# Earlier start of the first two slots' second-layer weights: SP fetch order and gate, and the place of slot 0's W2 split on ScalarE and VectorE

A Trainium2 kernel in raw Bass, reviewed for correctness before it was run.

## The reference

~~~python
import numpy as np
import jax
import jax.numpy as jnp
def _softmax(x, axis=-1):
    return jax.nn.softmax(x, axis=axis)
def _gelu(x):
    return jax.nn.gelu(x, approximate=True)
def _silu(x):
    return jax.nn.silu(x)
def _sigmoid(x):
    return jax.nn.sigmoid(x)
def _layernorm(x, axis=-1, eps=1e-05):
    m = jnp.mean(x, axis=axis, keepdims=True)
    v = jnp.var(x, axis=axis, keepdims=True)
    return (x - m) / jnp.sqrt(v + eps)
def _scatter_add(tgt, idx, src, axis=0):
    return tgt.at[idx].add(src)
def _segment_sum(src, seg, n):
    return jax.ops.segment_sum(src, seg, n)
kernel_name = 'mk_cond_seq_d2_seqx_r4_0108dc'
def setup_inputs(seed: int=0):
    np.random.seed(seed)
    _w = jnp.asarray
    def _rec_inputs():
        import jax
        import jax.numpy as jnp
        _rk = jax.random.key(seed)
        x = -0.0002928 + 1 * jax.random.normal(jax.random.fold_in(_rk, 1), (8, 256, 256), jnp.float32)
        _lenS = 256 - jax.random.randint(jax.random.fold_in(_rk, 7), (8,), 0, max(1, 256 // 4) + 1, jnp.int32)
        _lenS2 = 256 - jax.random.randint(jax.random.fold_in(_rk, 8), (8,), 0, max(1, 256 // 4) + 1, jnp.int32)
        itok_B_6_14 = jax.random.randint(jax.random.fold_in(_rk, 11), (8,), 6, 15, jnp.int32)
        condB_dt = jax.random.uniform(jax.random.fold_in(_rk, 12), (8,), jnp.float32, 0.0, 0.981965)
        return (x, itok_B_6_14, condB_dt)
    x, itok_B_6_14, condB_dt = _rec_inputs()
    def _L0_cond_setup():
        import jax, jax.numpy as jnp
        import numpy as np
        D = 256
        E = 8
        FF = 1024
        TOPK = 2
        S = 32
        SE = 64
        SH = 128
        B, T = (2, 512)
        def _forward(x, subject_ids, ln_g, ln_b, subj_emb, hyp_w1, hyp_b1, hyp_w2, hyp_b2, sty_w1, sty_b1, sty_w2, sty_b2, router_w, exp_w1, exp_b1, exp_w2, exp_b2):
            mu = x.mean(-1, keepdims=True)
            var = x.var(-1, keepdims=True)
            h = (x - mu) * jax.lax.rsqrt(var + 1e-05) * ln_g + ln_b
            m_t = h.mean(1, keepdims=True)
            v_t = h.var(1, keepdims=True)
            h_norm = (h - m_t) * jax.lax.rsqrt(v_t + 1e-08)
            se = subj_emb[subject_ids]
            hyp = jax.nn.relu(se @ hyp_w1 + hyp_b1) @ hyp_w2 + hyp_b2
            sty = jax.nn.relu(hyp @ sty_w1 + sty_b1) @ sty_w2 + sty_b2
            gamma, beta = jnp.split(sty, 2, axis=-1)
            gamma = jax.nn.softplus(gamma) + 1e-08
            h = h_norm * gamma[:, None, :] + beta[:, None, :]
            h_flat = h.reshape(-1, D)
            probs = jax.nn.softmax(h_flat @ router_w, axis=-1)
            gates, idx = jax.lax.top_k(probs, TOPK)
            gates = gates / gates.sum(-1, keepdims=True)
            N = h_flat.shape[0]
            combine = jnp.zeros((N, E), h_flat.dtype).at[jnp.arange(N)[:, None], idx].add(gates)
            hid = jax.nn.relu(jnp.einsum('nd,edf->nef', h_flat, exp_w1) + exp_b1)
            eout = jnp.einsum('nef,efd->ned', hid, exp_w2) + exp_b2
            y = jnp.einsum('ned,ne->nd', eout, combine)
            return x + y.reshape(x.shape)
        key = jax.random.key(seed)
        ks = jax.random.split(key, 16)
        n = lambda k, sh, s=0.02: jax.random.normal(k, sh, dtype=jnp.float32) * s
        return {'x': jax.random.normal(ks[0], (B, T, D), dtype=jnp.float32), 'subject_ids': jax.random.randint(ks[1], (B,), 0, S), 'ln_g': jnp.ones((D,), jnp.float32), 'ln_b': jnp.zeros((D,), jnp.float32), 'subj_emb': n(ks[2], (S, SE)), 'hyp_w1': n(ks[3], (SE, SH), 1.0 / np.sqrt(SE)), 'hyp_b1': jnp.zeros((SH,), jnp.float32), 'hyp_w2': n(ks[4], (SH, SH), 1.0 / np.sqrt(SH)), 'hyp_b2': jnp.zeros((SH,), jnp.float32), 'sty_w1': n(ks[5], (SH, SH // 2), 1.0 / np.sqrt(SH)), 'sty_b1': jnp.zeros((SH // 2,), jnp.float32), 'sty_w2': n(ks[6], (SH // 2, 2 * D), 1.0 / np.sqrt(SH // 2)), 'sty_b2': jnp.zeros((2 * D,), jnp.float32), 'router_w': n(ks[7], (D, E), 1.0 / np.sqrt(D)), 'exp_w1': n(ks[8], (E, D, FF), 1.0 / np.sqrt(D)), 'exp_b1': jnp.zeros((E, FF), jnp.float32), 'exp_w2': n(ks[9], (E, FF, D), 1.0 / np.sqrt(FF)), 'exp_b2': jnp.zeros((E, D), jnp.float32)}
    _L0_cond_all = _L0_cond_setup()
    _L0_cond_in = {k: v for k, v in _L0_cond_all.items() if k in ('ln_g', 'ln_b', 'subj_emb', 'hyp_w1', 'hyp_b1', 'hyp_w2', 'hyp_b2', 'sty_w1', 'sty_b1', 'sty_w2', 'sty_b2', 'router_w', 'exp_w1', 'exp_b1', 'exp_w2', 'exp_b2')}
    del _L0_cond_all
    def _L1_cond_setup():
        import jax, jax.numpy as jnp
        import numpy as np
        B, NX, NY = (16, 256, 256)
        def _grad(f, axis):
            fm = jnp.moveaxis(f, axis, -1)
            g = (jnp.roll(fm, -1, -1) - jnp.roll(fm, 1, -1)) * 0.5
            g0 = (-3.0 * fm[..., 0] + 4.0 * fm[..., 1] - fm[..., 2]) * 0.5
            gN = (3.0 * fm[..., -1] - 4.0 * fm[..., -2] + fm[..., -3]) * 0.5
            g = g.at[..., 0].set(g0).at[..., -1].set(gN)
            return jnp.moveaxis(g, -1, axis)
        def _grad2(f, axis):
            fm = jnp.moveaxis(f, axis, -1)
            g = jnp.roll(fm, -1, -1) - 2.0 * fm + jnp.roll(fm, 1, -1)
            g0 = 2.0 * fm[..., 0] - 5.0 * fm[..., 1] + 4.0 * fm[..., 2] - fm[..., 3]
            gN = 2.0 * fm[..., -1] - 5.0 * fm[..., -2] + 4.0 * fm[..., -3] - fm[..., -4]
            g = g.at[..., 0].set(g0).at[..., -1].set(gN)
            return jnp.moveaxis(g, -1, axis)
        key = jax.random.key(seed)
        k1, k2, k3, k4 = jax.random.split(key, 4)
        f = jax.random.uniform(k1, (B, NX, NY), dtype=jnp.float32)
        A_grid = jax.random.normal(k2, (2, NX, NY), dtype=jnp.float32)
        B_grid = jax.random.uniform(k3, (3, NX, NY), dtype=jnp.float32)
        dt = jax.random.uniform(k4, (B,), dtype=jnp.float32)
        return {'f': f, 'A_grid': A_grid, 'B_grid': B_grid, 'dt': dt}
    _L1_cond_all = _L1_cond_setup()
    _L1_cond_in = {k: v for k, v in _L1_cond_all.items() if k in ('A_grid', 'B_grid')}
    del _L1_cond_all
    return {'x': x, 'itok_B_6_14': itok_B_6_14, 'condB_dt': condB_dt, 'L0_cond_ln_g': _L0_cond_in['ln_g'], 'L0_cond_ln_b': _L0_cond_in['ln_b'], 'L0_cond_subj_emb': _L0_cond_in['subj_emb'], 'L0_cond_hyp_w1': _L0_cond_in['hyp_w1'], 'L0_cond_hyp_b1': _L0_cond_in['hyp_b1'], 'L0_cond_hyp_w2': _L0_cond_in['hyp_w2'], 'L0_cond_hyp_b2': _L0_cond_in['hyp_b2'], 'L0_cond_sty_w1': _L0_cond_in['sty_w1'], 'L0_cond_sty_b1': _L0_cond_in['sty_b1'], 'L0_cond_sty_w2': _L0_cond_in['sty_w2'], 'L0_cond_sty_b2': _L0_cond_in['sty_b2'], 'L0_cond_router_w': _L0_cond_in['router_w'], 'L0_cond_exp_w1': _L0_cond_in['exp_w1'], 'L0_cond_exp_b1': _L0_cond_in['exp_b1'], 'L0_cond_exp_w2': _L0_cond_in['exp_w2'], 'L0_cond_exp_b2': _L0_cond_in['exp_b2'], 'L1_cond_A_grid': _L1_cond_in['A_grid'], 'L1_cond_B_grid': _L1_cond_in['B_grid']}
def reference(x, itok_B_6_14, condB_dt, L0_cond_ln_g, L0_cond_ln_b, L0_cond_subj_emb, L0_cond_hyp_w1, L0_cond_hyp_b1, L0_cond_hyp_w2, L0_cond_hyp_b2, L0_cond_sty_w1, L0_cond_sty_b1, L0_cond_sty_w2, L0_cond_sty_b2, L0_cond_router_w, L0_cond_exp_w1, L0_cond_exp_b1, L0_cond_exp_w2, L0_cond_exp_b2, L1_cond_A_grid, L1_cond_B_grid):
    import jax
    import jax.numpy as jnp
    def _L0_cond_ref(x, subject_ids, ln_g, ln_b, subj_emb, hyp_w1, hyp_b1, hyp_w2, hyp_b2, sty_w1, sty_b1, sty_w2, sty_b2, router_w, exp_w1, exp_b1, exp_w2, exp_b2):
        import jax, jax.numpy as jnp
        import numpy as np
        D = 256
        E = 8
        FF = 1024
        TOPK = 2
        S = 32
        SE = 64
        SH = 128
        B, T = (2, 512)
        def _forward(x, subject_ids, ln_g, ln_b, subj_emb, hyp_w1, hyp_b1, hyp_w2, hyp_b2, sty_w1, sty_b1, sty_w2, sty_b2, router_w, exp_w1, exp_b1, exp_w2, exp_b2):
            mu = x.mean(-1, keepdims=True)
            var = x.var(-1, keepdims=True)
            h = (x - mu) * jax.lax.rsqrt(var + 1e-05) * ln_g + ln_b
            m_t = h.mean(1, keepdims=True)
            v_t = h.var(1, keepdims=True)
            h_norm = (h - m_t) * jax.lax.rsqrt(v_t + 1e-08)
            se = subj_emb[subject_ids]
            hyp = jax.nn.relu(se @ hyp_w1 + hyp_b1) @ hyp_w2 + hyp_b2
            sty = jax.nn.relu(hyp @ sty_w1 + sty_b1) @ sty_w2 + sty_b2
            gamma, beta = jnp.split(sty, 2, axis=-1)
            gamma = jax.nn.softplus(gamma) + 1e-08
            h = h_norm * gamma[:, None, :] + beta[:, None, :]
            h_flat = h.reshape(-1, D)
            probs = jax.nn.softmax(h_flat @ router_w, axis=-1)
            gates, idx = jax.lax.top_k(probs, TOPK)
            gates = gates / gates.sum(-1, keepdims=True)
            N = h_flat.shape[0]
            combine = jnp.zeros((N, E), h_flat.dtype).at[jnp.arange(N)[:, None], idx].add(gates)
            hid = jax.nn.relu(jnp.einsum('nd,edf->nef', h_flat, exp_w1) + exp_b1)
            eout = jnp.einsum('nef,efd->ned', hid, exp_w2) + exp_b2
            y = jnp.einsum('ned,ne->nd', eout, combine)
            return x + y.reshape(x.shape)
        return _forward(x, subject_ids, ln_g, ln_b, subj_emb, hyp_w1, hyp_b1, hyp_w2, hyp_b2, sty_w1, sty_b1, sty_w2, sty_b2, router_w, exp_w1, exp_b1, exp_w2, exp_b2)
    def _L1_cond_ref(f, A_grid, B_grid, dt):
        import jax, jax.numpy as jnp
        import numpy as np
        B, NX, NY = (16, 256, 256)
        def _grad(f, axis):
            fm = jnp.moveaxis(f, axis, -1)
            g = (jnp.roll(fm, -1, -1) - jnp.roll(fm, 1, -1)) * 0.5
            g0 = (-3.0 * fm[..., 0] + 4.0 * fm[..., 1] - fm[..., 2]) * 0.5
            gN = (3.0 * fm[..., -1] - 4.0 * fm[..., -2] + fm[..., -3]) * 0.5
            g = g.at[..., 0].set(g0).at[..., -1].set(gN)
            return jnp.moveaxis(g, -1, axis)
        def _grad2(f, axis):
            fm = jnp.moveaxis(f, axis, -1)
            g = jnp.roll(fm, -1, -1) - 2.0 * fm + jnp.roll(fm, 1, -1)
            g0 = 2.0 * fm[..., 0] - 5.0 * fm[..., 1] + 4.0 * fm[..., 2] - fm[..., 3]
            gN = 2.0 * fm[..., -1] - 5.0 * fm[..., -2] + 4.0 * fm[..., -3] - fm[..., -4]
            g = g.at[..., 0].set(g0).at[..., -1].set(gN)
            return jnp.moveaxis(g, -1, axis)
        Af = A_grid[None] * f[:, None]
        Bf = B_grid[None] * f[:, None]
        gradv_Af = _grad(Af[:, 0], 1) + _grad(Af[:, 1], 2)
        gradvv_Bf = _grad2(Bf[:, 0], 1) + _grad2(Bf[:, 1], 2) + _grad(_grad(Bf[:, 2], 2), 1) + _grad(_grad(Bf[:, 2], 1), 2)
        df = -gradv_Af + gradvv_Bf * 0.5
        f_new = f + df * dt[:, None, None]
        return jnp.maximum(f_new, 0.0)
    x = _L0_cond_ref(x, itok_B_6_14, L0_cond_ln_g, L0_cond_ln_b, L0_cond_subj_emb, L0_cond_hyp_w1, L0_cond_hyp_b1, L0_cond_hyp_w2, L0_cond_hyp_b2, L0_cond_sty_w1, L0_cond_sty_b1, L0_cond_sty_w2, L0_cond_sty_b2, L0_cond_router_w, L0_cond_exp_w1, L0_cond_exp_b1, L0_cond_exp_w2, L0_cond_exp_b2)
    x = _L1_cond_ref(x, L1_cond_A_grid, L1_cond_B_grid, condB_dt)
    return x
_drawn_inputs = setup_inputs
def setup_inputs(seed=0):
    import zlib
    import numpy as np
    out = dict(_drawn_inputs(seed))
    spreads = {'L0_cond_ln_g': (1.0, 0.2),
     'L0_cond_ln_b': (0.0, 0.1),
     'L0_cond_hyp_b1': (0.0, 0.1),
     'L0_cond_hyp_b2': (0.0, 0.1),
     'L0_cond_sty_b1': (0.0, 0.1),
     'L0_cond_sty_b2': (0.0, 0.1),
     'L0_cond_exp_b1': (0.0, 0.1),
     'L0_cond_exp_b2': (0.0, 0.1)}
    factors = {}
    for name, (base, spread) in spreads.items():
        noise = np.random.default_rng([zlib.crc32(name.encode()), seed]).standard_normal(out[name].shape)
        drawn = base * np.exp(spread * noise) if base else spread * noise
        out[name] = jnp.asarray(drawn.astype(out[name].dtype))
    for name, factor in factors.items():
        out[name] = (out[name] * factor).astype(out[name].dtype)
    return out
~~~

## The kernel before

This version passed the check below.

Parts that the change does not touch are left out, as marked.

~~~python
from contextlib import ExitStack
import numpy as np
import concourse.bass as bass
from concourse import mybir
ALU = mybir.AluOpType
ACT = mybir.ActivationFunctionType
F32 = mybir.dt.float32
F32R = mybir.dt.float32r
BF16 = mybir.dt.bfloat16
I32 = mybir.dt.int32
AX_X = mybir.AxisListType.X
P = 128
NB, T, D = 8, 256, 256
N = NB * T
NJ = N // P
KD = D // P
E, FF, TOPK = 8, 1024, 2
S_SUB, SE, SH = 32, 64, 128
FB = FF // P
ST = 256
TB = ST // P
NS = N * TOPK // ST + E - 1
NC = NS * TB
BANKS = FB // 2
EMPTY = 8192.0
C_IDENT = 0
C_PART = C_IDENT + P
C_BEFORE = C_PART + 2
C_EXPERT = C_BEFORE + P
C_SLOT = C_EXPERT + NJ * E
C_FRONT = C_SLOT + NS * E
C_D1 = C_FRONT
C_D2 = C_D1 + KD * T
C_EDGE = C_D2 + KD * T
C_ALL = C_EDGE + 24
# ... lines 36 to 45 left out
def constants():
# ... lines 47 to 50 left out
    c[:, C_EXPERT:C_EXPERT + NJ * E] = np.tile(np.arange(E), NJ)
# ... lines 52 to 63 left out
SMALL = {}
# ... lines 65 to 69 left out
SMALL_ALL = sum(v[1] for v in SMALL.values())
def pack(inputs):
    out = np.zeros((P, SMALL_ALL), np.float32)
    for name, (rows, cols, at) in SMALL.items():
        a = np.asarray(inputs["L0_cond_" + name])
        if name == "router_w":
            a = a.reshape(KD, P, E).transpose(1, 0, 2)
        elif a.ndim == 1 and cols > 1:
            a = a.reshape(cols, P).T
        out[:rows, at:at + cols] = a.reshape(rows, cols)
    return out
def moe_then_stencil(nc, x, ids, dt, exp_w1, exp_b1, exp_w2, exp_b2, a_grid, b_grid, small, consts, out):
    h_rows = nc.dram_tensor("h_rows", (N, D), F32, kind="Internal").ap()
    y_rows = nc.dram_tensor("y_rows", (TOPK * N, D), F32, kind="Internal").ap()
    ctx = ExitStack()
    with ctx:
        def sb(name, shape, dt_=F32):
            return ctx.enter_context(nc.sbuf_tensor(name, shape, dt_))
        def sem(name):
            return ctx.enter_context(nc.semaphore(name))
        psum = ctx.enter_context(nc.psum_tensor("psum", [P, 8, 512], F32))
# ... lines 91 to 97 left out
        src_i = sb("src_i", [P, NC + TB], I32)
        e_idx = sb("e_idx", [1, NS], I32)
        ones8 = sb("ones8", [P, E])
        b2_all = sb("b2_all", [P, E, D])
# ... lines 102 to 108 left out
        with ExitStack() as phase:
            def own(name, shape, dt_=F32):
                return phase.enter_context(nc.sbuf_tensor(name, shape, dt_))
# ... lines 112 to 121 left out
            dst_cur = own("dst_cur", [P, 2, TB], I32)
        w1_raw = [raw_a[:, i, :] for i in range(2)]
        w2_raw = [raw_b[:, i, :] for i in range(2)]
        with ExitStack() as phase:
            def own(name, shape, dt_=F32):
                return phase.enter_context(nc.sbuf_tensor(name, shape, dt_))
# ... lines 128 to 205 left out
        with ExitStack() as phase:
            def own(name, shape, dt_=F32):
                return phase.enter_context(nc.sbuf_tensor(name, shape, dt_))
# ... lines 209 to 243 left out
        e_ok = sem("e_ok")
        w1_in = [sem(f"w1_in{i}") for i in range(2)]
        w2_in = [sem(f"w2_in{i}") for i in range(2)]
        w1_hi, w1_lo, w2_hi, w2_lo = sem("w1_hi"), sem("w1_lo"), sem("w2_hi"), sem("w2_lo")
        h_hi, h_lo = sem("h_hi"), sem("h_lo")
# ... lines 249 to 254 left out
        src_ok, dst_ok = sem("src_ok"), sem("dst_ok")
        rows_in = [sem(f"rows_in{i}") for i in range(2)]
        y_out = [sem(f"y_out{i}") for i in range(2)]
        y_in = [[sem(f"y{c}_in{i}") for i in range(2)] for c in range(TOPK)]
        t_f, t_u2, t_p, t_q = (sem(n) for n in ("t_f", "t_u2", "t_p", "t_q"))
        t_u1, t_s, t_gf, t_mm, t_relu = (sem(n) for n in ("t_u1", "t_s", "t_gf", "t_mm", "t_relu"))
        t_keep, t_fd = sem("t_keep"), sem("t_fd")
        out_dma = [sem(f"out_dma{i}") for i in range(2)]
        grids_ok = sem("grids_ok")
        x_tok = x.rearrange("b (q p) d -> p (b q) d", p=P)
        out_tok = out.rearrange("b (q p) d -> p (b q) d", p=P)
        h_rows_tok = h_rows.rearrange("(j p) d -> p j d", p=P)
        y_rows_tok = y_rows.rearrange("(c j p) d -> c p j d", c=TOPK, p=P)
        w1_of = exp_w1.rearrange("e (k p) f -> p e k f", p=P)
        w2_of = exp_w2.rearrange("e (p b) d -> p e (b d)", b=FB)
        block = ctx.enter_context(nc.Block())
        NPAIR = NB // 2
        LOOP = range(1, (NS - 1) // 2)
        assert NS % 2 == 1
        STYLE = {0: range(5)}
        CHUNK = 8
        LATE = 3
        def rows_taken(b):
            return (htok_ok, b + 1) if b < LATE else (htok_late, b + 1 - LATE)
        @block.sync
        def _(sp):
            for i in range(4):
                sp.dma_start(x_sb[:, 4 * i:4 * i + 4, :], x_tok[:, 4 * i:4 * i + 4, :]).then_inc(x_in[i], 16)
            for b in range(NB):
                sp.wait_ge(*rows_taken(b))
                for j in range(2 * b, 2 * b + 2):
                    sp.dma_start(h_rows_tok[:, j, :].rearrange("p (k n) -> p k n", k=KD),
                                 h_tok[:, j, :, 0:P]).then_inc(hrows_out, 16)
            def weights(s, par):
                e = sp.value_load(e_idx[0:1, bass.DynSlice(s, 1)], min_val=0, max_val=E - 1)
                sp.wait_ge(w1_hi, s - 1)
                sp.wait_ge(w1_lo, s - 1)
                sp.dma_start(w1_raw[par].rearrange("p (k f) -> p k f", k=KD),
                             w1_of[:, bass.DynSlice(e, 1), :, :].rearrange("p e k f -> p (e k) f")
                             ).then_inc(w1_in[par], 16)
                sp.wait_ge(w2_hi, s - 1)
                sp.wait_ge(w2_lo, s - 1)
                sp.dma_start(w2_raw[par], w2_of[:, bass.DynSlice(e, 1), :].rearrange("p e n -> p (e n)")
                             ).then_inc(w2_in[par], 16)
            sp.wait_ge(e_ok, 1)
            sp.wait_ge(back_t, NB)
            def fetch(layer, s, par):
                e = sp.value_load(e_idx[0:1, s:s + 1], min_val=0, max_val=E - 1)
                if layer == 1:
                    sp.dma_start(w1_raw[par].rearrange("p (k f) -> p k f", k=KD),
                                 w1_of[:, bass.DynSlice(e, 1), :, :].rearrange("p e k f -> p (e k) f")
                                 ).then_inc(w1_in[par], 16)
                else:
                    sp.dma_start(w2_raw[par], w2_of[:, bass.DynSlice(e, 1), :].rearrange("p e n -> p (e n)")
                                 ).then_inc(w2_in[par], 16)
            fetch(1, 0, 0)
            fetch(1, 1, 1)
            sp.wait_ge(rows_in[0], 32)
            fetch(2, 0, 0)
            fetch(2, 1, 1)
            with sp.Fori(1, LOOP.stop) as m:
                for par in range(2):
                    weights(2 * m + par, par)
            weights(NS - 1, 0)
            sp.wait_ge(l2_done, NS)
            for par in range(2):
                sp.wait_ge(y_out[par], 32 * ((NS + 1 - par) // 2))
            for g in range(NPAIR):
                if g >= 2:
                    sp.wait_ge(t_f, g - 1)
                for c, buf in enumerate((Y1, Y2)):
                    sp.dma_start(buf[g % 2].rearrange("p (j d) -> p j d", j=4),
                                 y_rows_tok[c, :, 4 * g:4 * g + 4, :]).then_inc(y_in[c][g % 2], 16)
            for g in range(NPAIR):
                sp.wait_ge(t_relu, g + 1)
                sp.dma_start(out_tok[:, 4 * g:4 * g + 4, :],
                             OUT[g % 2].rearrange("p (j d) -> p j d", j=4)).then_inc(out_dma[g % 2], 16)
            for par in range(2):
                sp.wait_ge(out_dma[par], 16 * (NPAIR // 2))
            sp.wait_ge(hrows_out, 16 * NJ)
        @block.scalar
        def _(act):
            def load(dst, src, s):
                act.dma_start(dst, src).then_inc(s, 16)
            load(id_i[:, :], ids.rearrange("(a b) -> a b", a=1).partition_broadcast(S_SUB), sty_in)
            load(cst[:, 0:C_BEFORE], consts[:, 0:C_BEFORE], ident_in)
            load(small_sb[:, :], small, sty_in)
            load(cst[:, C_BEFORE:C_FRONT], consts[:, C_BEFORE:C_FRONT], cst_in)
            act.wait_ge(half_set, 1)
            act.activation(warm[:, :], half[:, :], ACT.Copy)
            def style(i):
                act.wait_ge(sty_pe, i + 1)
                if i == 0:
                    last = act.activation(se_t[:, :], banks[1][0:SE, 0:NB], ACT.Copy)
                elif i == 1:
                    last = act.activation(hy1[:, :], banks[1][:, 8:8 + NB], ACT.Relu, bias=hb1[:, 0:1])
                elif i == 2:
                    last = act.activation(hy2[:, :], banks[1][:, 16:16 + NB], ACT.Identity, bias=hb2[:, 0:1])
                elif i == 3:
                    last = act.activation(sy1[:, :], banks[1][0:SH // 2, 24:24 + NB], ACT.Relu, bias=sbi1[:, 0:1])
                else:
                    for c in range(4):
                        last = act.activation(sty[:, c, :], banks[1][:, 32 + 8 * c:40 + 8 * c], ACT.Identity,
                                              bias=sbi2[:, c:c + 1])
                last.then_inc(sty_act, 1)
            def front(b):
# ... lines 361 to 371 left out
            def rows(b):
                act.wait_ge(back_t, b + 1)
                at = 6 if b % 2 == 0 else 2
                act.activation(h_tok[:, 2 * b:2 * b + 2, :, :],
                               psum[:, at:at + 2, 0:KD * (P + E)].rearrange("p j (k n) -> p j k n", k=KD),
# ... lines 377 to 387 left out
                    act.wait_ge(sty_act, 5)
                    act.activation(gabs[:, :, :], sty[:, 0:KD, :], ACT.Abs).then_inc(sty_act, 1)
                    act.wait_ge(sty_act, 6)
                    act.activation(gexp[:, :, :], gabs[:, :, :], ACT.Exp, scale=-1.0).then_inc(sty_act, 1)
                    act.wait_ge(sty_act, 7)
                    act.activation(gln[:, :, :], gexp[:, :, :], ACT.Ln, bias=ones8[:, 0:1]).then_inc(sty_act, 1)
                if 0 <= i - 4 < LATE:
                    rows(i - 4)
                if i == 4:
                    load(cst[:, C_FRONT:C_ALL], consts[:, C_FRONT:C_ALL], grid_in)
                    load(b1_all[:, :, :], exp_b1.rearrange("e (p b) -> p e b", b=FB), exp_in)
                    load(b2_all[:, :, :], exp_b2.rearrange("(a e) d -> a e d", a=1).partition_broadcast(P), exp_in)
                    load(grid[:, 0:2, :, :], a_grid.rearrange("g (q p) d -> p g q d", p=P), grid_in)
                    load(grid[:, 2:5, :, :], b_grid.rearrange("g (q p) d -> p g q d", p=P), grid_in)
                    load(dt_b[:, :], dt.rearrange("(a b) -> a b", a=1).partition_broadcast(P), grid_in)
            act.wait_ge(gap_ok, 1)
            act.activation(e2[:, :], gap[:, :], ACT.Exp).then_inc(e2_ok, 1)
            act.wait_ge(ohcol_ok, 1)
            act.activation(tok[:, 0, :, :], oh_col[:, :, :], ACT.Copy,
                           scale=cst[:, C_PART + 1:C_PART + 2]).then_inc(tok0_ok, 1)
            def split_w1(s, par, landed, first=False):
                act.wait_ge(w1_in[par], landed)
                if not first:
                    act.wait_ge(l1_done, BANKS * (s - 1))
                act.activation(w_split[:, 0, par, 0, :].rearrange("p (k b f) -> p k b f", k=KD, b=FB),
                               w1_raw[par].rearrange("p (k f b) -> p k b f", k=KD, b=FB),
                               ACT.Copy).then_inc(w1_hi, 1)
            def split_w2(s, par, landed, first=False):
                act.wait_ge(w2_in[par], landed)
                if not first:
                    act.wait_ge(l2_done, s - 1)
                act.activation(w_split[:, 1, par, 0, :], w2_raw[par], ACT.Copy).then_inc(w2_hi, 1)
            def split_h(s, par, first=False, bank=6):
                act.wait_ge(tr_done, s + 1)
                if not first:
                    act.wait_ge(l1_done, BANKS * (s - 1))
                act.activation(slot_h[:, par, 0, :, :], banks[bank].rearrange("p (k n) -> p k n", k=KD),
                               ACT.Copy).then_inc(h_hi, 1)
            def step(s, par, landed, begin=BANKS, last_slot=False):
                e = act.value_load(e_idx[0:1, bass.DynSlice(s, 1)], min_val=0, max_val=E - 1)
                act.activation(b1_cur[:, par, :],
                               b1_all[:, bass.DynSlice(e, 1), :].rearrange("p e b -> p (e b)"),
                               ACT.Copy).then_inc(b1_ok, 1)
                act.wait_ge(b1_ok, s + 1)
                if not last_slot and begin > 0:
                    split_w1(s + 1, 1 - par, landed + 16 * par)
                for bank in range(BANKS):
                    act.wait_ge(l1_done, BANKS * s + bank + 1)
                    if begin > 0 or bank >= 2:
                        act.wait_ge(hid_lo, BANKS * s + bank - 1)
                    for i in range(2):
                        blk = 2 * bank + i
                        last = act.activation(relu[:, bank % 2, i, :], banks[bank][:, ST * i:ST * i + ST],
                                              ACT.Relu, bias=b1_cur[:, par, blk:blk + 1])
                    last.then_inc(relu_ok, 1)
                    if begin == 0 and bank == 3:
                        split_w2(s, par, landed, first=True)
                if not last_slot and begin > 0:
                    split_h(s + 1, 1 - par)
                if begin > 0:
                    split_w2(s, par, landed, first=begin < 2)
            act.wait_ge(exp_in, 32)
            act.wait_ge(e_ok, 1)
            split_w1(0, 0, 16, first=True)
            split_w1(1, 1, 16, first=True)
            split_h(0, 0, first=True)
            split_h(1, 1, first=True, bank=7)
            step(0, 0, 16, begin=0)
            step(1, 1, 16, begin=1)
            with act.Fori(1, LOOP.stop) as m:
                for par in range(2):
                    step(2 * m + par, par, 16 * m + 16)
            step(NS - 1, 0, 16 * ((NS - 1) // 2) + 16, last_slot=True)
            def relu_out(g):
                act.wait_ge(t_mm, g + 1)
                if g >= 2:
                    act.wait_ge(out_dma[g % 2], 16 * (g // 2))
                act.activation(OUT[g % 2].rearrange("p (i q d) -> p q i d", i=2, q=2),
                               psum[:, 2 * g:2 * g + 2, :].rearrange("p q (i d) -> p q i d", i=2),
                               ACT.Relu).then_inc(t_relu, 1)
            act.wait_ge(grids_ok, 1)
            act.wait_ge(l2_done, NS)
            act.wait_ge(y_ok, NS)
            def keep(g):
                if g >= 2:
                    act.wait_ge(t_gf, g - 1)
                for i in range(2):
                    last = act.activation(GG[g % 2][:, 512 * i:512 * i + 512],
                                          grid[:, 3, :, :].rearrange("p q d -> p (q d)"), ACT.Identity,
                                          bias=ones8[:, 0:1], scale=dt_n[:, 2 * g + i:2 * g + i + 1])
                last.then_inc(t_keep, 1)
            keep(0)
            for g in range(NPAIR):
                if g >= 2:
                    act.wait_ge(t_s, g - 1)
                    act.wait_ge(t_u2, g - 1)
                act.wait_ge(t_f, g + 1)
                for i in range(2):
                    last = act.activation(FD[g % 2][:, 512 * i:512 * i + 512], FV[g % 2][:, 512 * i:512 * i + 512],
                                          ACT.Copy, scale=dt_b[:, 2 * g + i:2 * g + i + 1])
                last.then_inc(t_fd, 1)
                if g < NPAIR - 1:
                    keep(g + 1)
# ... lines 491 to 494 left out
        def _(pool):
            pool.memset(half[:, :], -0.5).then_inc(half_set, 1)
            pool.wait_ge(half_set, 1)
            def number(out, pattern):
                pool.iota(out, pattern=pattern, base=0, channel_multiplier=0,
                          allow_small_or_imprecise_dtypes=True).then_inc(iota_ok, 1)
            for i in range(NB + 3):
                if i < NB:
# ... lines 503 to 513 left out
            def gather(s, par, ring):
# ... lines 515 to 518 left out
                for t in range(TB):
                    pool.indirect_dma_start(
                        out=gathered[:, par, t, :], out_offset=None, in_=h_rows,
                        in_offset=bass.IndirectOffsetOnAxis(ap=src_cur[:, par, t:t + 1], axis=0),
                    ).then_inc(rows_in[par], 16)
            def scatter(s, par, halves=False):
                pool.wait_ge(y_half if halves else y_ok, 1 if halves else s + 1)
                pool.wait_ge(dst_ok, s + 1)
                pool.sem_inc(pool_go, 1)
                for t in range(TB):
                    if halves and t == 1:
                        pool.wait_ge(y_ok, s + 1)
                    pool.indirect_dma_start(
                        out=y_rows, out_offset=bass.IndirectOffsetOnAxis(ap=dst_cur[:, par, t:t + 1], axis=0),
                        in_=y_sb[:, par, t, :], in_offset=None, bounds_check=TOPK * N - 1, oob_is_err=False,
                    ).then_inc(y_out[par], 16)
            def high(s, par, ring):
                for bank in range(BANKS):
                    pool.wait_ge(relu_ok, BANKS * s + bank + 1)
                    if ring and bank == 0:
                        pool.wait_ge(l2_done, s - 1)
                    pool.sem_inc(pool_go, 1)
                    pool.tensor_scalar(hid[:, par, 0, 2 * bank:2 * bank + 2, :], relu[:, bank % 2, :, :],
                                       1.0, 0.0, ALU.mult, ALU.add).then_inc(hid_hi, 1)
            pool.wait_ge(hrows_out, 16 * NJ)
            gather(0, 0, False)
            gather(1, 1, False)
            for s in range(2):
                gather(s + 2, s, True)
                high(s, s, False)
            with pool.Fori(1, LOOP.stop) as m:
                for par in range(2):
                    s = 2 * m + par
                    gather(s + 2, par, True)
                    high(s, par, True)
                    scatter(s - 2, par)
            high(NS - 1, 0, True)
            scatter(NS - 3, 0)
            scatter(NS - 2, 1)
            scatter(NS - 1, 0, halves=True)
            for g in range(NPAIR):
                par = g % 2
# ... lines 561 to 574 left out
        def _(pe):
            def style(i):
                if i == 0:
                    pe.wait_ge(sty_in, 32)
                    pe.wait_ge(sty_dve, 1)
                    last = pe.matmul(banks[1][0:SE, 0:NB], emb[:, :], oh_s[:, :], start=True, stop=True)
                else:
                    pe.wait_ge(sty_act, i)
                if i == 1:
                    last = pe.matmul(banks[1][:, 8:8 + NB], hw1[:, :], se_t[:, :], start=True, stop=True)
                elif i == 2:
                    last = pe.matmul(banks[1][:, 16:16 + NB], hw2[:, :], hy1[:, :], start=True, stop=True)
                elif i == 3:
                    last = pe.matmul(banks[1][0:SH // 2, 24:24 + NB], sw1[:, :], hy2[:, :], start=True, stop=True)
                elif i == 4:
                    for c in range(4):
                        last = pe.matmul(banks[1][:, 32 + 8 * c:40 + 8 * c], sw2[:, P * c:P * c + P], sy1[:, :],
                                         start=True, stop=True)
                last.then_inc(sty_pe, 1)
            pe.wait_ge(ident_in, 16)
# ... lines 595 to 603 left out
            def back(b):
# ... lines 605 to 607 left out
                for q in range(2):
                    for k in range(KD):
                        at = (P + E) * k
                        last = pe.matmul(banks[(6 if b % 2 == 0 else 2) + q][:, at:at + P + E],
                                         hT[:, k, T * b + P * q:T * b + P * q + P], eye_rw[:, k, :],
                                         start=True, stop=True)
                last.then_inc(back_t, 1)
            for i in range(NB + 3):
# ... lines 616 to 624 left out
            rank = banks[2][:, 0:NJ * E]
            pe.matmul(rank, before_bf[:, :], m_bf[:, :, :].rearrange("p j e -> p (j e)"), start=True, stop=False)
            for d in range(1, NJ):
                pe.matmul(rank[:, E * d:NJ * E], ones_bf[:, :],
# ... lines 629 to 634 left out
            for t in range(TOPK * NJ):
                if t % CHUNK == 0:
                    pe.wait_ge(ohrow_ok, t // CHUNK + 1)
                for part in range(2):
                    last = pe.matmul(banks[1][:, 128:128 + NC], oh_row[:, :, t], tok[:, part, :, t],
                                     start=(t == 0 and part == 0), stop=(t == TOPK * NJ - 1 and part == 1))
            last.then_inc(perm_mm, 1)
            def turn(s, par, mr, first=False, bank=6):
                pe.wait_ge(rows_in[par], mr)
                if not first:
                    pe.wait_ge(h_hi, s)
                    pe.wait_ge(h_lo, s)
                for k in range(KD):
                    for t in range(TB):
                        last = pe.transpose(banks[bank][:, ST * k + P * t:ST * k + P * t + P],
                                            gathered[:, par, t, P * k:P * k + P], ident)
                last.then_inc(tr_done, 1)
            PARTS = ((0, 0), (0, 1), (1, 0))
            def layer1(s, par, first=False):
                pe.wait_ge(w1_hi, s + 1)
                pe.wait_ge(w1_lo, s + 1)
                pe.wait_ge(h_hi, s + 1)
                pe.wait_ge(h_lo, s + 1)
                for blk in range(FB):
                    bank = blk // 2
                    if blk % 2 == 0 and not first:
                        pe.wait_ge(relu_ok, BANKS * s + bank - 3)
                    n = 0
                    for k in range(KD):
                        for w, h in PARTS:
                            at = (k * FB + blk) * P
                            last = pe.matmul(banks[bank][:, ST * (blk % 2):ST * (blk % 2) + ST],
                                             w_split[:, 0, par, w, at:at + P], slot_h[:, par, h, k, :],
                                             start=(n == 0), stop=(n == 3 * KD - 1))
# ... lines 669 to 671 left out
            def layer2(s, par, ring, halves=False):
# ... lines 673 to 677 left out
                for t in range(TB):
                    bank = 4 + par
                    if halves and t == 1:
                        pe.wait_ge(y_ok, s)
                        bank = 5 - par
                    n = 0
                    for blk in range(FB):
                        for h, w in PARTS:
                            last = pe.matmul(banks[bank][:, D * t:D * t + D],
                                             hid[:, par, h, blk, P * t:P * t + P],
                                             w_split[:, 1, par, w, D * blk:D * blk + D],
                                             start=(n == 0), stop=(n == 3 * FB - 1))
                            n += 1
                    if halves and t == 0:
                        last.then_inc(l2_half, 1)
                last.then_inc(l2_done, 1)
            turn(0, 0, 32, first=True)
            turn(1, 1, 32, first=True, bank=7)
            layer1(0, 0, first=True)
            layer1(1, 1)
            turn(2, 0, 64)
# ... lines 699 to 702 left out
            with pe.Fori(1, LOOP.stop) as m:
                layer1(2 * m + 1, 1)
                turn(2 * m + 2, 0, 32 * m + 64)
                layer2(2 * m, 0, True)
                layer1(2 * m + 2, 0)
                turn(2 * m + 3, 1, 32 * m + 64)
                layer2(2 * m + 1, 1, True)
            layer2(NS - 1, 0, True, halves=True)
            def rows_mm(g, q, w, v, k, start=False, stop=False):
                v = v.rearrange("p (i q d) -> p q i d", i=2, q=2)
# ... lines 713 to 719 left out
            for g in range(NPAIR + 1):
                if g >= 1:
                    pe.wait_ge(t_s, g)
                    for q in range(2):
                        last = rows_mm(g - 1, q, ident, SM[(g - 1) % 2], q, stop=True)
                    last.then_inc(t_mm, 1)
                if g < NPAIR:
                    pe.wait_ge(t_gf, g + 1)
                    for q in range(2):
                        rows_mm(g, q, ident, GF[g % 2], q, start=True)
                    pe.wait_ge(t_u2, g + 1)
                    along_rows(g, C_D2, U2)
# ... lines 732 to 734 left out
        def _(dve):
# ... lines 736 to 741 left out
            def front(i):
# ... lines 743 to 761 left out
                if do_chan:
                    dve.wait_ge(pre_ok, chan + 1)
                    for k in range(KD):
                        last = dve.bn_stats(st2[:, chan, k, :], h_pre[:, k, T * chan:T * chan + T])
                if not (do_tok or do_aff or do_chan):
                    return
                link(last)
# ... lines 769 to 785 left out
            def late_rows(b):
                dve.wait_ge(back_t, b + 1)
                at = 6 if b % 2 == 0 else 2
                link(dve.tensor_copy(h_tok[:, 2 * b:2 * b + 2, :, :],
                                     psum[:, at:at + 2, 0:KD * (P + E)].rearrange("p j (k n) -> p j k n", k=KD)))
# ... lines 791 to 844 left out
            link(dve.tensor_reduce(e_sum[:, :], e_cmp[:, :, :], AX_X, ALU.add))
            dve.tensor_scalar(e_idx[:, :], e_sum[:, :], -1.0, None, ALU.add).then_inc(e_ok, 1)
            link(dve.tensor_scalar(base[:, :], t_off[:, :], float(ST), None, ALU.mult))
            link(dve.tensor_tensor(pos[:, :, :], banks[2][:, 0:NJ * E].rearrange("p (j e) -> p j e", e=E),
# ... lines 849 to 858 left out
            TC = TOPK * NJ
# ... lines 860 to 883 left out
            def source(s, par, ring):
                dve.wait_ge(rows_in[par], ring)
                dve.tensor_copy(src_cur[:, par, :], src_i[:, bass.DynSlice(TB * s, TB)]).then_inc(src_ok, 1)
            def low_w1(s, par):
                dve.wait_ge(w1_hi, s + 1)
                dve.tensor_tensor(w_split[:, 0, par, 1, :].rearrange("p (k b f) -> p (k b) f", k=KD, b=FB)
                                  .rearrange("p (k b) f -> p k b f", k=KD),
                                  w1_raw[par].rearrange("p (k f b) -> p k b f", k=KD, b=FB),
                                  w_split[:, 0, par, 0, :].rearrange("p (k b f) -> p k b f", k=KD, b=FB).bitcast(F32),
                                  ALU.subtract).then_inc(w1_lo, 1)
            def low_w2(s, par):
                dve.wait_ge(w2_hi, s + 1)
                dve.tensor_tensor(w_split[:, 1, par, 1, :], w2_raw[par], w_split[:, 1, par, 0, :].bitcast(F32),
                                  ALU.subtract).then_inc(w2_lo, 1)
            def low_h(s, par, bank=6):
                dve.wait_ge(h_hi, s + 1)
                dve.tensor_tensor(slot_h[:, par, 1, :, :], banks[bank].rearrange("p (k n) -> p k n", k=KD),
                                  slot_h[:, par, 0, :, :].bitcast(F32), ALU.subtract).then_inc(h_lo, 1)
            def low_hid(s, par):
                for bank in range(BANKS):
                    dve.wait_ge(hid_hi, BANKS * s + bank + 1)
                    dve.tensor_tensor(hid[:, par, 1, 2 * bank:2 * bank + 2, :], relu[:, bank % 2, :, :],
                                      hid[:, par, 0, 2 * bank:2 * bank + 2, :].bitcast(F32),
                                      ALU.subtract).then_inc(hid_lo, 1)
            def finish(s, par, ring, halves=False):
                e = dve.value_load(e_idx[0:1, bass.DynSlice(s, 1)], min_val=0, max_val=E - 1)
                if ring is not None:
                    dve.wait_ge(y_out[par], ring)
                dve.tensor_copy(dst_cur[:, par, :], dst_i[:, bass.DynSlice(TB * s, TB)]).then_inc(dst_ok, 1)
                y = banks[4 + par].rearrange("p (t d) -> p t d", t=TB)
                if halves:
                    dve.wait_ge(l2_half, 1)
                    dve.tensor_tensor(y_sb[:, par, 0:1, :], y[:, 0:1, :], b2_all[:, bass.DynSlice(e, 1), :],
                                      ALU.add).then_inc(y_half, 1)
                    y, t0 = banks[5 - par].rearrange("p (t d) -> p t d", t=TB)[:, 1:TB, :], 1
                else:
                    t0 = 0
                dve.wait_ge(l2_done, s + 1)
                dve.tensor_tensor(y_sb[:, par, t0:TB, :], y,
                                  b2_all[:, bass.DynSlice(e, 1), :].broadcast_to([P, TB - t0, D]),
                                  ALU.add).then_inc(y_ok, 1)
            low_w1(0, 0)
            low_w1(1, 1)
            low_h(0, 0)
            low_h(1, 1, bank=7)
            dve.wait_ge(exp_in, 32)
            def dve_step(s, par, gathered_by, scattered_by, first=False, turned=False):
                source(s + 2, par, gathered_by)
                if not first:
                    finish(s - 2, par, scattered_by)
                if not turned:
                    low_w1(s + 1, 1 - par)
                low_hid(s, par)
                if not turned:
                    low_h(s + 1, 1 - par)
                low_w2(s, par)
            for s in range(4):
                dve_step(s, s % 2, 32 * (s // 2) + 32, None, first=s < 2, turned=s == 0)
            with dve.Fori(2, LOOP.stop) as m:
                for par in range(2):
                    dve_step(2 * m + par, par, 32 * m + 32, 32 * m - 32)
            dve.wait_ge(grid_in, 64)
            A0, A1, B0, B1, B2 = (grid[:, n, :, :].rearrange("p q d -> p (q d)") for n in range(5))
            dve.tensor_scalar(dt_n[:, :], dt_b[:, :], -1.0, None, ALU.mult)
            dve.tensor_tensor(gr[:, 0, :], B1, A1, ALU.subtract)
            dve.tensor_tensor(gr[:, 1, :], B1, A1, ALU.add)
            ew = cst[:, C_EDGE:C_EDGE + 24].rearrange("p (n c) -> p n c", n=3)
            for at, cols in ((slice(0, 4), slice(0, 4)), (slice(4, 8), slice(D - 4, D))):
                for n, gi, dst in ((0, 3, edge_w[:, 0, 0:KD, at]), (1, 1, edge_t[:, :, at]),
                                   (2, 4, edge_w[:, 1, 0:KD, at])):
                    last = dve.tensor_tensor(dst, grid[:, gi, :, cols], ew[:, n:n + 1, at].broadcast_to([P, KD, 4]),
                                             ALU.mult)
            link(last)
            link(dve.tensor_tensor(edge_w[:, 0, 0:KD, :], edge_w[:, 0, 0:KD, :], edge_t[:, :, :], ALU.add))
            dve.tensor_copy(edge_w[:, :, KD:2 * KD, :], edge_w[:, :, 0:KD, :])
            dve.tensor_scalar(gr[:, 2, :], B2, 0.5, None, ALU.mult)
            dve.tensor_scalar(gr[:, 0:2, :], gr[:, 0:2, :], 0.5, None, ALU.mult).then_inc(grids_ok, 1)
            last_round = (NS - 1) // 2
            finish(NS - 3, 0, 32 * (last_round - 1))
            low_hid(NS - 1, 0)
            low_w2(NS - 1, 0)
            finish(NS - 2, 1, 32 * (last_round - 1))
            finish(NS - 1, 0, 32 * last_round, halves=True)
            dve.wait_ge(grids_ok, 1)
            def edge_cols(v):
                ends = v.rearrange("p r (s c) -> p r s c", c=4)
                return ends[:, :, 0:D // 4:D // 4 - 1, :]
            def add_up(g):
                dve.wait_ge(y_in[0][g % 2], 16 * (g // 2 + 1))
                y1, y2, f, f0 = (v[g % 2].rearrange("p (j d) -> p j d", j=4) for v in (Y1, Y2, FV, F0))
                if g >= 2:
                    dve.wait_ge(t_fd, g - 1)
                    dve.wait_ge(t_gf, g - 1)
                for j in range(4):
                    last = dve.scalar_tensor_tensor(out=f0[:, j, :], in0=y1[:, j, :],
                                                    scalar=gates[:, 0, 4 * g + j:4 * g + j + 1],
                                                    in1=x_sb[:, 4 * g + j, :], op0=ALU.mult, op1=ALU.add)
                link(last)
                dve.wait_ge(y_in[1][g % 2], 16 * (g // 2 + 1))
                for j in range(4):
                    last = dve.scalar_tensor_tensor(out=f[:, j, :], in0=y2[:, j, :],
                                                    scalar=gates[:, 1, 4 * g + j:4 * g + j + 1],
# ... lines 986 to 1011 left out
            def along_columns(g):
                par = g % 2
                pv, qv = rows_of(PP[par]), rows_of(PQ[par])
                if g == NPAIR - 1:
                    dve.tensor_tensor(wide(PP[par]), over(gr[:, 0, :]), wide(FD[par]), ALU.mult)
                    link(dve.tensor_tensor(wide(PQ[par]), over(gr[:, 1, :]), wide(FD[par]), ALU.mult))
                else:
                    dve.wait_ge(t_p, g + 1)
                    dve.wait_ge(t_q, g + 1)
# ... lines 1021 to 1029 left out
_INS = ['x', 'itok_B_6_14', 'condB_dt', 'L0_cond_exp_w1', 'L0_cond_exp_b1', 'L0_cond_exp_w2', 'L0_cond_exp_b2',
        'L1_cond_A_grid', 'L1_cond_B_grid']
def kernel(**inputs):
# ... lines 1033 to 1037 left out
    for name, a in {**given, "small": pack(inputs), "constants": constants()}.items():
        arrays[f"in_{name}_dram"] = a
        args.append(nc.dram_tensor(f"in_{name}_dram", a.shape, mybir.dt.from_np(a.dtype), kind="ExternalInput").ap())
    args.append(nc.dram_tensor("out_0_dram", (NB, T, D), F32, kind="ExternalOutput").ap())
# ... lines 1042 to 1045 left out
~~~

## The change

The first two slots' expert weights should arrive and be split sooner, so that the first second-layer matmul is not kept waiting. SP reads both expert numbers up front, issues both W1 loads, and starts the W2 loads once the slot 0 gather has made its first progress rather than when it has ended. ScalarE then takes the high part of slot 0's W2 before that slot's relu work, and VectorE takes the low part before its `low_hid` work. The steady loop is left as it was.

~~~diff
--- before.py
+++ after.py
@@ -297,22 +297,17 @@
                 sp.dma_start(w2_raw[par], w2_of[:, bass.DynSlice(e, 1), :].rearrange("p e n -> p (e n)")
                              ).then_inc(w2_in[par], 16)
             sp.wait_ge(e_ok, 1)
             sp.wait_ge(back_t, NB)
-            def fetch(layer, s, par):
-                e = sp.value_load(e_idx[0:1, s:s + 1], min_val=0, max_val=E - 1)
-                if layer == 1:
-                    sp.dma_start(w1_raw[par].rearrange("p (k f) -> p k f", k=KD),
-                                 w1_of[:, bass.DynSlice(e, 1), :, :].rearrange("p e k f -> p (e k) f")
-                                 ).then_inc(w1_in[par], 16)
-                else:
-                    sp.dma_start(w2_raw[par], w2_of[:, bass.DynSlice(e, 1), :].rearrange("p e n -> p (e n)")
-                                 ).then_inc(w2_in[par], 16)
-            fetch(1, 0, 0)
-            fetch(1, 1, 1)
-            sp.wait_ge(rows_in[0], 32)
-            fetch(2, 0, 0)
-            fetch(2, 1, 1)
+            first_e = [sp.value_load(e_idx[0:1, s:s + 1], min_val=0, max_val=E - 1) for s in range(2)]
+            for s in range(2):
+                sp.dma_start(w1_raw[s].rearrange("p (k f) -> p k f", k=KD),
+                             w1_of[:, bass.DynSlice(first_e[s], 1), :, :].rearrange("p e k f -> p (e k) f")
+                             ).then_inc(w1_in[s], 16)
+            sp.wait_ge(rows_in[0], 16)
+            for s in range(2):
+                sp.dma_start(w2_raw[s], w2_of[:, bass.DynSlice(first_e[s], 1), :].rearrange("p e n -> p (e n)")
+                             ).then_inc(w2_in[s], 16)
             with sp.Fori(1, LOOP.stop) as m:
                 for par in range(2):
                     weights(2 * m + par, par)
             weights(NS - 1, 0)
@@ -430,8 +425,10 @@
                                ACT.Copy).then_inc(b1_ok, 1)
                 act.wait_ge(b1_ok, s + 1)
                 if not last_slot and begin > 0:
                     split_w1(s + 1, 1 - par, landed + 16 * par)
+                if begin == 0:
+                    split_w2(s, par, landed, first=True)
                 for bank in range(BANKS):
                     act.wait_ge(l1_done, BANKS * s + bank + 1)
                     if begin > 0 or bank >= 2:
                         act.wait_ge(hid_lo, BANKS * s + bank - 1)
@@ -439,10 +436,8 @@
                         blk = 2 * bank + i
                         last = act.activation(relu[:, bank % 2, i, :], banks[bank][:, ST * i:ST * i + ST],
                                               ACT.Relu, bias=b1_cur[:, par, blk:blk + 1])
                     last.then_inc(relu_ok, 1)
-                    if begin == 0 and bank == 3:
-                        split_w2(s, par, landed, first=True)
                 if not last_slot and begin > 0:
                     split_h(s + 1, 1 - par)
                 if begin > 0:
                     split_w2(s, par, landed, first=begin < 2)
@@ -930,14 +925,16 @@
             def dve_step(s, par, gathered_by, scattered_by, first=False, turned=False):
                 source(s + 2, par, gathered_by)
                 if not first:
                     finish(s - 2, par, scattered_by)
-                if not turned:
+                if turned:
+                    low_w2(s, par)
+                    low_hid(s, par)
+                else:
                     low_w1(s + 1, 1 - par)
-                low_hid(s, par)
-                if not turned:
+                    low_hid(s, par)
                     low_h(s + 1, 1 - par)
-                low_w2(s, par)
+                    low_w2(s, par)
             for s in range(4):
                 dve_step(s, s % 2, 32 * (s // 2) + 32, None, first=s < 2, turned=s == 0)
             with dve.Fori(2, LOOP.stop) as m:
                 for par in range(2):
~~~

## The check

The check is the build for the chip, then a run in the instruction-level simulator with its race detector on. The run must end, and the outputs must be finite and agree with the reference within bounds. The ways it can end:

A. it passes
B. a data race: two accesses to the same memory (SBUF, PSUM or DRAM) that nothing orders, a PSUM bank conflict among them
C. a semaphore race: a wait that different increments can meet, or an increment or clear that is not ordered with a wait and can change what the wait sees
D. deadlock or hang: instructions wait on each other for ever, whether the build finds the cycle, the simulator stops, or the run times out
E. NaN or inf turns up in an output or on the way
F. wrong values: finite, but they differ from the reference by more than the check allows
G. a read of memory that was never written or still holds another tile's data, or an access out of bounds
H. the build refuses the kernel: no space, an operand or instruction that the hardware rules do not allow, or a check of the builder such as low-precision accumulation
I. the chip stops the program with an error

## The review, before the run

**SP gate on `rows_in[0]`, the riskiest edit.** `gather(0, 0, False)` runs `for t in range(TB)` with `TB = 2`. It issues two `indirect_dma_start` calls, each with `.then_inc(rows_in[par], 16)`. Nothing stands between the two calls, so both are in flight together on one semaphore.

- The old gate, `wait_ge(rows_in[0], 32)`, was the full total of both transfers, so only one set of increments could meet it.
- The new gate is `sp.wait_ge(rows_in[0], 16)`. The first transfer alone can meet it, the second alone can meet it, or part of each can, for instance 9 + 7.
- The Trainium skill's "DMA: Bandwidth & Descriptors" says that a transfer's engines finish independently, and that two in-flight DMAs sharing a semaphore can fill each other's count. Issue order on the Pool queue therefore does not settle which transfer the value 16 stands for.

The visible code otherwise avoids such partial waits. The four `x` loads have four semaphores `x_in[i]`. The waits `sty_in` 32, `exp_in` 32, `grid_in` 64 and `hrows_out` `16 * NJ` are totals. The other `rows_in` waits (32, 64, `32 * m + 32`, `32 * m + 64`) are whole pairs. This new wait is the exception.

Physically the gate may be harmless. SP does not read `gathered`, and any increment at all proves that Pool passed `pool.wait_ge(hrows_out, 16 * NJ)`. A race detector judges the wait itself, however, and this one can be met by different unordered increments.

**Later gathers on the same semaphore.** `gather(2, 0, True)` appears to follow `source(2, 0, 32)`, which waits for 32, though its own wait lines are not shown. Those increments come too late to confuse a wait for 16.

**Early `split_w2(0)` on ScalarE.** It waits `w2_in[0] >= 16`, which comes from SP's single W2 load for slot 0. That load depends on SP and the gather only, not on any relu. `split_h(0)` and `split_h(1)` run before it and wait on `tr_done`, so the gathers are complete by then. The `w2_hi` order is still slot 0, 1, 2 and onward.

**VectorE step 0.** `low_w2(0, 0)` waits `w2_hi >= 1`, which ScalarE now gives before the relu loop. ScalarE's `hid_lo` waits begin at bank 2 of step 0 and need `low_hid(0)`, which follows `low_w2`. The chain is SP, ScalarE split, VectorE low part, then `low_hid`. It has no cycle. Had only VectorE moved, ScalarE and VectorE would have deadlocked, but both moved.

**Reuse of `w2_raw`.** `weights(2, 0)` waits `w2_hi >= 1` and `w2_lo >= 1`, which are slot 0's two reads. `weights(3, 1)` waits for 2. Both are safe.

**Counts.** `w1_in` and `w2_in` still get 16 per slot, and `w1_hi`, `w1_lo`, `w2_hi` and `w2_lo` still get one per slot. The loop waits are unchanged.

**Memory shared with the front phase.** The weight buffers may overlay front-phase buffers, whose allocations are not shown. Slot 0's W2 split used to run after `l1_done` 4, hence after `w1_lo` and all VectorE front work. Now it follows `w2_in[0]`, `tr_done` 2 and the slot 0 `b1_ok`. If VectorE still touched an overlaid buffer, that would be a data race. This cannot be closed from the visible lines, but it is less likely than the semaphore fault.

**Values, shapes and PSUM.** The weight slices, access patterns and split arithmetic are identical. No bank assignment changes. Holding two `value_load` results at once costs one more live register. Both are bounded 0 to `E - 1`, and each indexes its own load.

The place that deserves the least trust is `sp.wait_ge(rows_in[0], 16)`.

A 12%, B 7%, C 74%, D 3%, E 0.5%, F 1%, G 1%, H 1%, I 0.5%

Forecast: C

## The result

The version failed with a semaphore race.

~~~text
SemaphoreRace: SP (I-111) waits for semaphore $162 rows_in0 >= 16, which can be met by Pool (I-645) (incremented it to 16) and also by Pool (I-648) (incremented it to 32): on hardware the wait may pass after either.
~~~

## The repair

A later version passed the same check. Against the failing version:

~~~diff
--- before.py
+++ after.py
@@ -297,19 +297,19 @@
                 sp.dma_start(w2_raw[par], w2_of[:, bass.DynSlice(e, 1), :].rearrange("p e n -> p (e n)")
                              ).then_inc(w2_in[par], 16)
             sp.wait_ge(e_ok, 1)
             sp.wait_ge(back_t, NB)
             first_e = [sp.value_load(e_idx[0:1, s:s + 1], min_val=0, max_val=E - 1) for s in range(2)]
             for s in range(2):
                 sp.dma_start(w1_raw[s].rearrange("p (k f) -> p k f", k=KD),
                              w1_of[:, bass.DynSlice(first_e[s], 1), :, :].rearrange("p e k f -> p (e k) f")
                              ).then_inc(w1_in[s], 16)
-            sp.wait_ge(rows_in[0], 16)
+            sp.wait_ge(rows_in[0], 32)
             for s in range(2):
                 sp.dma_start(w2_raw[s], w2_of[:, bass.DynSlice(first_e[s], 1), :].rearrange("p e n -> p (e n)")
                              ).then_inc(w2_in[s], 16)
             with sp.Fori(1, LOOP.stop) as m:
                 for par in range(2):
                     weights(2 * m + par, par)
             weights(NS - 1, 0)
             sp.wait_ge(l2_done, NS)
             for par in range(2):
~~~

## Why

The fault is the new gate on SP, `sp.wait_ge(rows_in[0], 16)`. It asks for half of a total that two unordered transfers build up together.

**The count.** `rows_in[0]` is first raised by `gather(0, 0, False)`. Its loop `for t in range(TB)` has `TB = 2` trips, and each trip issues an `indirect_dma_start` with `.then_inc(rows_in[par], 16)`. No wait stands between the two calls in that loop, so both transfers may be in flight at once. `gather(1, 1, False)` counts on `rows_in[1]`, so the first two increments of `rows_in[0]` are the two of slot 0. They take it from 0 to 16 and from 16 to 32. These are the increments the tool names: Pool (I-645), "incremented it to 16", and Pool (I-648), "incremented it to 32".

**The race.** In the simulated run the t = 0 transfer brings the count to 16, but nothing orders it before the t = 1 transfer. The value 16 may come from either one, and SP's wait (I-111) cannot tell which. The message says so: "on hardware the wait may pass after either." The wait therefore has no fixed meaning, whatever SP does next.

**The repair.** It changes one line back to `sp.wait_ge(rows_in[0], 32)`. That is the full total of the slot 0 gather. Reaching 32 needs both transfers, in whichever order they end.

Later increments of `rows_in[0]` come from `gather(2, 0, True)`. `source(2, 0, ...)` on VectorE waits for 32 before it raises `src_ok`. The lines of `gather` that would wait for `src_ok` are not printed, but both the version before and the repaired version passed with the wait at 32.

This is a cure and not a silencing. The wait now stands for one state, "slot 0 is gathered". The price is that the W2 loads again start only when that gather has ended, so that part of the intended gain is lost. How much time it was worth is not shown.

A way to keep the early start would be a separate semaphore for the t = 0 transfer, with SP waiting for 16 on it and the other waiters changed to match. Not run.

**Lines with no part in it.** The `first_e` list in place of `fetch`, the earlier `split_w2(s, par, landed, first=True)` on ScalarE, and the reordered `low_w2` and `low_hid` on VectorE all remain in the version that passed. That also answers, for the passing version, the worry about an overlay on front-phase buffers and any worry about a cycle between ScalarE and VectorE.

**Not settled.** The evidence does not show what the gate is for. SP does not read `gathered` before or after it. The gate may only pace the loads, or it may protect memory that `w2_raw` shares with the front phase, whose allocation is not shown.

## On a chip

On a chip the wait could pass after either transfer, or after a mix of partial counts from both: the Trainium skill's "DMA: Bandwidth & Descriptors" says that two in-flight DMAs sharing a semaphore can fill each other's count. By the printed code the result would probably be only a varying start time for the W2 loads, since SP reads no gathered row and any increment shows that Pool passed `pool.wait_ge(hrows_out, 16 * NJ)`. Wrong data on a chip is not shown.

## The review in hindsight

The review was right and named the exact line. The deciding step was to count the increments behind the number. `TB = 2` transfers of 16 each share `rows_in[0]` with nothing between them, so of the counts up to 32, only the full 32 needs every increment of both, and 16 can be met by either.

It then compared the new wait with the other visible ones (`sty_in` 32, `exp_in` 32, `grid_in` 64, the `rows_in` waits of 32 and 64) and found that each of those is a full total, which made the new one stand out.

It also kept apart "harmless to the data" from "accepted by the detector". It noted that SP does not read `gathered`, and still forecast the semaphore race, because the detector judges the wait itself.

The overlay with front-phase buffers was left open at 7% for a data race, fairly, as those allocations are not printed. The repaired version keeps the moved splits and passed. No real flaw.

## What to carry to other kernels

When a change lowers a wait on a DMA semaphore, list the transfers that may be in flight on that semaphore at that moment and add their increments to the count already complete. A wait between that count and the full total can be met by different sets of their increments, and the order of issue on one queue does not decide which.
To act on the first of several transfers that may be in flight together on one semaphore, give that transfer its own semaphore; otherwise wait for the total.
Such a wait can fail the check even where the waiter reads none of the transferred bytes.
